# A change to a kernel

A Trainium2 kernel in raw Bass. Each change is traced through the code before it is run; then its result is given, and at the end why.

## The inputs

The reference program's inputs, by name, type and shape:

~~~text
x: float32 [10000, 128]
adj: float32 [10000, 10000]
L0_gnn_item_feat: float32 [10000, 128]
L0_gnn_W_item: float32 [128, 128]
L0_gnn_b_item: float32 [128]
L0_gnn_W_user: float32 [128, 128]
L0_gnn_b_user: float32 [128]
L1_gnn_W: float32 [128, 128]
L1_gnn_a: float32 [256, 1]
~~~

## The kernel

This version passes the check below. Parts that the changes do not touch are left out, as marked.

~~~python
from contextlib import ExitStack
import concourse.bass as bass
from concourse import mybir
ALU = mybir.AluOpType
ACT = mybir.ActivationFunctionType
F32 = mybir.dt.float32
U8 = mybir.dt.uint8
U32 = mybir.dt.uint32
AX_X = mybir.AxisListType.X
P = 128
D = 128
Q = 32
A = P // Q
IB = 512
TPB = IB // P
SB = 2 * IB
SPC = 8
# ... lines 18 to 22 left out
def resnorm_two_graph_layers(nc, x, adj, item, w_item, b_item, w_user, b_user, w_att, a_att, out):
    N = x.shape[0]
    NB = N // IB
# ... lines 26 to 35 stand in the diff
    HC = NC // 2
    RAW = 5
    HG = IB // Q // 2
    PW = 2 * SPC * Q
    UPB = NC
    HALVES = 2 * NC
    NK = (NB + 1) // 2
    KW = IB + TAIL
# ... lines 44 to 58 stand in the diff
        def sem(name):
            return ctx.enter_context(nc.semaphore(name))
        mask_dram = nc.dram_tensor("mask_scratch", [NB + 1, P, NC * WB], U32, kind="Internal").ap()
# ... lines 62 to 80 stand in the diff
        assert SPC * SB <= (NK - 1) * SB
        mask_out = sb("mask_out", [P, 2, SPC * IB], U8)
        packing = sb("packing", [P, 6 * WB], U32)
        packed = sb("packed", [P, 2, HC * WB], U32)
        area_p = sb("area_p", [P, 2 * NC * SB // 4])
# ... lines 86 to 104 stand in the diff
        w_fin = sb("w_fin", [P, OD])
        b_item_row = sb("b_item_row", [P, D])
        b_user_col = sb("b_user_col", [P, 1])
# ... lines 108 to 113 left out
        ts_row = sb("ts_row", [2 * TPB, P])
        t_max = sb("t_max", [P, NB + 2])
        t_part = sb("t_part", [P, 1])
# ... lines 117 to 126 stand in the diff
        std_o = sb("std_o", [P, 2 * TPB])
# ... lines 128 to 139 stand in the diff
        weights_loaded = sem("weights_loaded")
        constants_made = sem("constants_made")
        weights_turned = sem("weights_turned")
        weights_turned_sb = sem("weights_turned_sb")
        wa_product = sem("wa_product")
        wa_sb = sem("wa_sb")
        setup_products = sem("setup_products")
        z_right_made = sem("z_right_made")
        item_loaded = [sem(f"item_loaded{i}") for i in range(len(ITEM_GROUPS))]
# ... lines 149 to 151 left out
        vectors_sb = sem("vectors_sb")
        first_x_turned = sem("first_x_turned")
        w_item_turned = sem("w_item_turned")
        w_item_turned_sb = sem("w_item_turned_sb")
        item_turned = sem("item_turned")
# ... lines 157 to 163 stand in the diff
        mask_made = sem("mask_made")
# ... lines 165 to 170 left out
        x_turned = sem("x_turned")
        relu_done = sem("relu_done")
# ... lines 173 to 192 left out
        t_loaded = [sem("t_loaded0"), sem("t_loaded1")]
# ... lines 194 to 196 left out
        awh_loaded = [sem("awh_loaded0"), sem("awh_loaded1"), sem("awh_loaded2")]
        right_ready = sem("right_ready")
        s_loaded = [sem("s_loaded0"), sem("s_loaded1")]
        s_capped = sem("s_capped")
        f_ready = sem("f_ready")
# ... lines 202 to 207 left out
        step_contracted = sem("step_contracted")
# ... lines 209 to 230 left out
        last_rows_dve = sem("last_rows_dve")
# ... lines 232 to 252 stand in the diff
            return [(t, min(P, width - t * P)) for t in range(-(-width // P))]
        PARTS = [(0, IB // P), (IB // P, len(tiles_of(KW)))]
# ... lines 255 to 280 left out
        def load_items(eng, group, quarters):
            chunks = ITEM_GROUPS[group]
            n = steps_of(chunks[0])
            for a in quarters:
# ... lines 285 to 287 left out
                if n == SPC:
                    rows = rows.rearrange("(c j s) d -> j c (s d)", c=len(chunks), j=Q)
                    home = home.rearrange("p (c s) d -> p c (s d)", c=len(chunks))
# ... lines 291 to 296 stand in the diff
            blocks_in = x_in.rearrange("p (b f) -> p b f", f=Q)
            for a in quarters:
                cols = slice(a * Q, (a + 1) * Q)
                if width == IB:
                    src = x[bass.ds(k * IB, IB), cols].rearrange("(b i) f -> i b f", i=Q)
                    eng.dma_start(blocks_in[a * Q:(a + 1) * Q, :, :], src).then_inc(x_loaded, 16)
                else:
                    full = TAIL // Q
                    src = x[NB * IB:NB * IB + full * Q, cols].rearrange("(b i) f -> i b f", i=Q)
                    eng.dma_start(blocks_in[a * Q:(a + 1) * Q, 0:full, :], src).then_inc(x_loaded, 16)
                    rest = TAIL - full * Q
                    eng.dma_start(blocks_in[a * Q:a * Q + rest, full, :], x[N - rest:N, cols]).then_inc(x_loaded, 16)
        @block.sync
        def _(sp):
            sp.dma_start(w_in[:, 0, :], w_item).then_inc(w_item_loaded, 16)
            load_items(sp, 0, (0, 1))
            sp.dma_start(vectors[:, 0:D], b_item.rearrange("(a d) -> a d", a=1)).then_inc(vectors_loaded, 16)
            sp.dma_start(vectors[:, D:3 * D], a_att.rearrange("d a -> a d")).then_inc(vectors_loaded, 16)
            sp.dma_start(vectors[:, 3 * D:4 * D], b_user.rearrange("(a d) -> a d", a=1)).then_inc(vectors_loaded, 16)
            for group in range(1, len(ITEM_GROUPS)):
# ... lines 317 to 323 stand in the diff
                    load_adjacency(sp, k, u, width, (0, 1))
                    if u == RAW and first:
                        sp.dma_start(w_in[:, 1, :], w_user).then_inc(weights_loaded, 16)
                        sp.dma_start(x_in, x[0:IB, :].rearrange("(p t) d -> p (t d)", t=TPB)).then_inc(first_x_loaded, 16)
# ... lines 328 to 332 left out
            def load_x1(k):
                if not is_first(k):
                    sp.wait_ge(residual2_added, k)
                sp.dma_start(x1_in.rearrange("p (t d) -> p t d", d=D),
                             x1_dram[bass.ds(k * SB, SB), :].rearrange("(t p) d -> p t d", p=P)).then_inc(x1_loaded, 16)
            def load_t(part):
                for lo in ((0,) if part == 0 else (Q, 2 * Q)):
                    n = min(STEPS, lo + Q) - lo
# ... lines 341 to 353 stand in the diff
            load_mask(1, 1)
            sp.wait_ge(t_stored_dram, 16 * (NB - 2))
# ... lines 356 to 367 left out
            sp.wait_ge(half_turned, last + HALVES)
            sp.wait_ge(s_stored_dram, 16 * (NB + 1))
# ... lines 370 to 376 stand in the diff
                        load_mask(k + 2, par)
                    load_x1(k + 1)
# ... lines 379 to 387 left out
        def _(pool):
            nc.gpsimd.memset(ones[:, :], 1.0).then_inc(constants_made, 1)
            nc.gpsimd.memset(ident, 0.0).then_inc(constants_made, 1)
# ... lines 391 to 401 stand in the diff
            nc.gpsimd.memset(t_max[:, :], LOWEST).then_inc(constants_made, 1)
            pool.wait_ge(constants_made, 4)
            nc.gpsimd.affine_select(out=drop_last[:, :], in_=ident, compare_op=ALU.not_equal, fill=-1.0, base=1 - P,
                                    pattern=[[0, P]], channel_multiplier=1).then_inc(constants_made, 1)
# ... lines 406 to 440 stand in the diff
                for s in range(n):
                    mm = nc.tensor.matmul(h_banks[c % 2][s // 4][:, (s % 4) * D:(s % 4 + 1) * D],
                                          item_t[:, c % 2, s * P:(s + 1) * P], w_t[:, 0, :], start=True, stop=True)
                mm.then_inc(h_product, 1)
            def keep_busy(bank, n):
                for _ in range(n):
                    nc.tensor.matmul(bank[:, 0:P], ones[:, :], ones[:, :], start=True, stop=True)
            pe.wait_ge(constants_made, 1)
            for a in range(A):
                rows = slice(a * Q, (a + 1) * Q)
                nc.tensor.matmul((banks[0], banks[1], banks[3], banks[6])[a][:, 0:2 * P], ones[rows, :],
                                 ones[rows, None, :].to_broadcast([Q, 2, P]), start=True, stop=True, tile_position=(a * Q, 0))
# ... lines 453 to 465 stand in the diff
                if 1 <= c < NC - 1:
# ... lines 467 to 470 left out
            def weight_products(c):
                if c == 4:
                    pe.wait_ge(h_ready, NC)
                    pe.wait_ge(weights_loaded, 16 * 2)
                    for n in (1, 2):
                        mm = nc.tensor.transpose(ps_weights[n - 1][:, 0:D], w_in[:, n, :], ident)
                    mm.then_inc(weights_turned, 1)
# ... lines 478 to 488 stand in the diff
                    pe.wait_ge(constants_made, 7)
                    nc.tensor.matmul(ps_setup[1][:, 0:D], drop_last[:, :], w_in[:, 2, :], start=True, stop=True).then_inc(setup_products, 1)
            def z_rows(k, width):
# ... lines 492 to 499 left out
                mm.then_inc(z_rows_ready, 1)
            def scores_back(k):
                pe.wait_ge(scores_made, k + 1)
# ... lines 503 to 527 stand in the diff
                    else:
                        if c == 2:
                            z_rows(k - 1, IB)
# ... lines 531 to 545 stand in the diff
                    pe.wait_ge(exp_done, k)
                for t, m in tiles_of(width):
# ... lines 548 to 554 stand in the diff
                    if first and b % SG == 0:
# ... lines 556 to 568 stand in the diff
                        pe.wait_ge(x1_summed, NB + 1)
                        for t in range(TPB):
                            mm = nc.tensor.matmul(ps_top[:, 0:1], x1_acc[:, t * P:(t + 1) * P], ones[:, 0:1],
                                                  start=t == 0, stop=t == TPB - 1)
                        mm.then_inc(x1_sum_product, 1)
# ... lines 574 to 586 left out
            last_products(1)
# ... lines 588 to 598 stand in the diff
                steps = steps_of(c)
                groups = HG if half == 0 or width == IB else TG - HG
# ... lines 601 to 608 left out
            def residual(k, width):
                dve.wait_ge(relu_done, k + 1)
                nc.vector.tensor_tensor(yz[:, 0:width], yz[:, 0:width], x_t[:, 0:width], ALU.add).then_inc(residual_added, 1)
            def x_transposed(k, width):
# ... lines 613 to 619 stand in the diff
                nc.vector.transpose(x_t[:, 0:width], x_in[:, 0:width]).then_inc(x_turned, 1)
# ... lines 621 to 691 left out
            for c in range(NC):
                if c == NC - 3:
# ... lines 694 to 700 stand in the diff
                    last = nc.vector.tensor_tensor(h[:, c * SPC + 4 * q:c * SPC + 4 * q + m, :],
# ... lines 702 to 708 stand in the diff
                    if not (first and c == 0):
                        half_transposed(k, c, 0, width)
                    if not first or c >= 2:
                        pack2(*two)
                    if not (first and c == 0):
                        half_transposed(k, c, 1, width)
                    if not first or c >= 2:
                        pack3(*two)
                    if not first or c >= 1:
                        pack1(*one)
                    if first and c == 5:
                        dve.wait_ge(weights_turned, 1)
                        for n in (1, 2):
                            last = nc.vector.tensor_copy(w_t[:, n, :], ps_weights[n - 1][:, 0:D])
# ... lines 723 to 735 stand in the diff
                        x_transposed(k, width)
                    if not first:
                        if c == 4:
                            row_stats1(k - 1, IB)
                        if c == 5:
                            scores(k - 1, IB)
                            normed(k - 1, IB)
                        if c == 6:
                            summed(k - 1, IB)
# ... lines 745 to 773 left out
            nc.vector.tensor_scalar(shift[:, 1:2], top, 1.0 - SLOPE, None, ALU.mult).then_inc(shifts_made, 1)
            def capped(k):
                dve.wait_ge(s_loaded[0 if is_first(k) else 1], 16)
# ... lines 777 to 788 stand in the diff
                dve.wait_ge(x1_sum_product, 1)
                nc.vector.tensor_scalar(not_last[:, :], ident[:, P - 1:P], -1.0, 1.0, ALU.mult, ALU.add).then_inc(empty_steps, 1)
# ... lines 791 to 824 left out
            def scales2(k, width):
                nt = len(tiles_of(width))
                dve.wait_ge(norm2_deviations, k + 1)
                nc.vector.reciprocal(rstd_o[:, 0:nt], std_o[:, 0:nt]).then_inc(norm2_steps, 1)
# ... lines 829 to 835 stand in the diff
                for c in range(NC):
                    if first and c == Q // SPC:
# ... lines 838 to 856 left out
                    if first and c == 0:
# ... lines 858 to 860 left out
                        pack1(NB, NC - 1, TW)
                        pack2(NB, NC - 1, TW)
# ... lines 863 to 869 stand in the diff
                    if first and c == 7:
                        empty_rows()
                    if not first:
                        if c == 2:
                            reciprocals_of(k - 1, SB)
                        if c == 4:
                            row_stats2(k - 1, SB)
                        if c == 5:
# ... lines 878 to 883 stand in the diff
                n, mine, order = hi - lo, slice(lo * D, hi * D), range(lo, hi)
                per_bank = 2 if part == 0 else n
                dve.wait_ge(last_product, part + 1)
# ... lines 887 to 934 left out
        def _(act):
# ... lines 936 to 940 left out
            for c in range(NC):
                act.wait_ge(item_turned, c + 1)
                if c in (2, 4, 6):
# ... lines 944 to 950 stand in the diff
                    last = nc.scalar.copy(turned[:, 4 * q:4 * q + m, :], item_banks[c % 2][q][:, 0:m * P].rearrange("p (s q) -> p s q", s=m))
                last.then_inc(item_turned_sb, 1)
# ... lines 953 to 964 left out
            def loads_ahead(k, c, nxt):
                for u in (c + RAW - 1, c + RAW):
                    if u < UPB:
                        load_adjacency(act, k, u, IB if nxt else TW, (2, 3))
                        if u == RAW and is_first(k):
# ... lines 970 to 980 stand in the diff
                if not is_first(k):
# ... lines 982 to 987 left out
            def scores_out(k):
# ... lines 989 to 992 left out
                nc.scalar.copy(ts_row[:, :], ps_tst[0:2 * TPB, 0:P]).then_inc(scores_sb, 1)
# ... lines 994 to 1007 stand in the diff
                            deviations(k - 1, IB)
                        if c == 6:
                            x1_stored(k - 1)
                        if c == 8:
# ... lines 1012 to 1035 stand in the diff
                nc.scalar.activation(c_col[:, lo:hi], t, ACT.Exp, bias=shift[:, 1:2], scale=-(1.0 - SLOPE)).then_inc(columns_made, 1)
# ... lines 1037 to 1040 left out
            def right_factors(lo, hi):
                for g in range(lo // SG, -(-hi // SG)):
                    n = min(hi, (g + 1) * SG)
                    for b in range(g * SG, n):
                        nc.scalar.activation(awh[:, b, 0:D - 1], awh[:, b, 0:D - 1], ACT.Copy, scale=ab_col[:, b:b + 1])
                    nc.scalar.copy(awh[:, g * SG:n, D - 1:D], ab_col[:, g * SG:n, None]).then_inc(right_ready, 1)
# ... lines 1047 to 1055 left out
            columns(1)
# ... lines 1057 to 1068 stand in the diff
                if not first:
# ... lines 1070 to 1149 left out
~~~

## The check

Each version is built for the chip and then run in the instruction-level simulator with its race detector on. The run must end, and the outputs must be finite and agree with the reference within bounds. A version can fail by a data race, a semaphore race, a deadlock, NaN or inf, wrong values, a read of memory that it has not written, or a refusal by the build. The simulator fills memory that was never written with NaN and refuses most reads of bytes that still belong to an earlier tile.

## Change 1, to the kernel above

~~~diff
--- before.py
+++ after.py
@@ -26,10 +26,12 @@
     TAIL = N - NB * IB
     TG = -(-TAIL // Q)
     TW = TG * Q
-    STEPS = -(-N // P)
+    STEPS = N // P
+    LEFT = N - STEPS * P
+    TILES = STEPS + 1
     WIN = STEPS * Q
-    BASE = [0, WIN, 2 * WIN, N - WIN]
-    DUP = 3 * WIN - BASE[3]
+    BASE = [a * WIN for a in range(A)]
+    GROUPS = (NB + 1) // A
     NC = -(-STEPS // SPC)
     LS = STEPS - (NC - 1) * SPC
     NP = NB * IB + IB
@@ -44,15 +46,17 @@
     TZ = D + 2
     OD = D + 1
     SG = 4
-    SGROUPS = -(-STEPS // SG)
+    RGROUPS = -(-TILES // SG)
     S1 = 64
     SPLIT = STEPS - 2 * SPC
     ITEM_GROUPS = [(0,), (1,), (2,)] + [(c, c + 1) for c in range(3, NC - 1, 2)] + [(NC - 1,)]
     WB = IB // 4
-    assert NC % 2 == 0 and NB % 2 == 1 and UPB % RAW == 0 and 0 < DUP < P and TG > HG and NK == NC
+    assert NC % 2 == 0 and NB % 2 == 1 and UPB % RAW == 0 and 0 < LEFT <= Q and (NB + 1) % A == 0 and GROUPS == NK // 2 and TG > HG and NK == NC
     assert TAIL == 2 * P + 16 and S1 % SG == 0 and BASE[3] + S1 * Q <= NB * IB and BASE[3] + Q * Q <= (NB - 2) * IB
     def steps_of(c):
         return SPC if c < NC - 1 else LS
+    def tiles_of_h(c):
+        return SPC if c < NC - 1 else LS + 1
     with ExitStack() as ctx:
         def sb(name, shape, dt=F32):
             return ctx.enter_context(nc.sbuf_tensor(name, shape, dt))
@@ -62,19 +66,20 @@
         x1_dram = nc.dram_tensor("x1_scratch", [NP, D], F32, kind="Internal").ap()
         t_dram = nc.dram_tensor("t_scratch", [1, NP], F32, kind="Internal").ap()
         s_dram = nc.dram_tensor("s_scratch", [1, NP], F32, kind="Internal").ap()
-        area_h = sb("area_h", [P, STEPS * D])
+        area_h = sb("area_h", [P, TILES * D])
         h = area_h[:, :].rearrange("p (s d) -> p s d", d=D)
         uw = SPC * SB // 4
         unpacked = area_h[:, 0:2 * uw].bitcast(U32).rearrange("p (b s w) -> p b s w", b=2, s=SPC)
         sums, quot, relu_p, exp_n, x1_in = (area_h[:, 2 * uw + i * SB:2 * uw + (i + 1) * SB] for i in range(5))
-        assert 2 * uw + 5 * SB <= STEPS * D
+        f_left = area_h[:, 2 * uw + 5 * SB:2 * uw + 5 * SB + IB]
+        assert 2 * uw + 5 * SB + IB <= TILES * D
         raw_words = RAW * HG * PW
         area_r = sb("area_r", [P, raw_words])
         raw = area_r[:, :].rearrange("p (r g w) -> p r g w", r=RAW, g=HG)
-        awh = area_r[:, 0:STEPS * D].rearrange("p (s d) -> p s d", d=D)
+        awh = area_r[:, 0:TILES * D].rearrange("p (s d) -> p s d", d=D)
         F0 = raw_words - NP
         f_row = area_r[:, F0:F0 + NP]
-        assert F0 >= STEPS * D
+        assert F0 >= TILES * D
         adj_t = sb("adj_t", [P, 2, SPC * IB])
         prob = adj_t[:, :, :].rearrange("p b (s w) -> p (b s) w", w=SB)
         prob_late = f_row[:, 0:SPC * SB].rearrange("p (s w) -> p s w", w=SB)
@@ -86,19 +91,25 @@
         packed_in = area_p[:, :].bitcast(U32).rearrange("p (b c w) -> p b c w", b=2, c=NC)
         item_t = area_p[:, 0:2 * SPC * D].rearrange("p (b w) -> p b w", b=2)
         vectors = area_p[0:1, 2 * SPC * D:2 * SPC * D + 4 * D]
+        left_t = area_p[:, 4 * SPC * IB // 4:4 * SPC * IB // 4 + IB]
+        raw_left = area_p[:, 4 * SPC * IB // 4 + IB:4 * SPC * IB // 4 + 2 * IB].rearrange("p (g w) -> p g w", w=Q)
+        left_mask = sb("left_mask", [P, GROUPS * IB], U8)
         area_s = sb("area_s", [P, 4, IB])
         x_in = area_s[:, 0, :]
         x_t, yz = area_s[:, 1, :], area_s[:, 2, :]
         x1_rows = area_s[:, 3, :].rearrange("p (t d) -> p t d", d=D)
+        prob_left = area_s[:, 2, :]
         o_out = area_s[:, 0:2, :].rearrange("p b (t d) -> p (b t) d", d=D)
         bit_of = sb("bit_of", [P, SPC], U32)
-        bit_inv = sb("bit_inv", [P, STEPS])
+        bit_inv = sb("bit_inv", [P, TILES])
         table_warm = sb("table_warm", [P, 3])
         z_right = sb("z_right", [P, TZ])
         ident = z_right[:, 0:P]
         ones = sb("ones", [P, P])
         drop_last = sb("drop_last", [P, P])
         w_in = sb("w_in", [P, 3, D])
+        a_col, ab_col, c_col = (w_in[:, :, :].rearrange("p n d -> p (n d)")[:, i * TILES:(i + 1) * TILES] for i in range(3))
+        t_cols = drop_last[:, 0:3 * Q]
         w_t = sb("w_t", [P, 3, D])
         a_cols = sb("a_cols", [P, 2])
         w_ts = sb("w_ts", [P, 2])
@@ -117,10 +128,6 @@
         t_top = sb("t_top", [1, 1])
         shift = sb("shift", [P, 4])
         t_blocks = sb("t_blocks", [P, 3 * Q])
-        t_cols = sb("t_cols", [P, 3 * Q])
-        a_col = sb("a_col", [P, STEPS])
-        ab_col = sb("ab_col", [P, STEPS])
-        c_col = sb("c_col", [P, STEPS])
         den_inv = sb("den_inv", [P, 2 * TPB])
         stats = sb("stats", [P, 2 * TPB, 6])
         mv = sb("mv", [P, 2 * TPB, 2])
@@ -128,12 +135,13 @@
         rstd_o = sb("rstd_o", [P, 2 * TPB])
         mean_r = sb("mean_r", [P, 2 * TPB])
         banks = [ctx.enter_context(nc.psum_tensor(f"bank{i}", [P, IB], F32)) for i in range(8)]
-        acc1 = (banks[5], banks[0])
-        ps_z, ps_tst = banks[3:5], banks[2]
-        ps_weights = banks[0:2]
+        acc1 = (banks[5], banks[0], banks[1], banks[2])
+        ps_z, ps_tst = banks[3:5], banks[6]
+        ps_weights, ps_x, ps_wa = banks[3:5], banks[6], banks[7]
+        ps_w_item, ps_vectors = banks[6:8]
         item_banks = (banks[4:6], banks[2:4])
         h_banks = (banks[0:2], banks[6:8])
-        ps_setup = banks[6:8]
+        ps_setup = banks[3:5]
         acc2 = (banks[0:2], banks[2:4])
         ps_out = banks[4:7]
         ps_top = banks[7]
@@ -157,7 +165,13 @@
         item_turned_sb = sem("item_turned_sb")
         h_product = sem("h_product")
         h_ready = sem("h_ready")
-        h_cleared = sem("h_cleared")
+        left_cleared = sem("left_cleared")
+        left_loaded = sem("left_loaded")
+        left_turned = sem("left_turned")
+        left_masked = sem("left_masked")
+        left_contracted = sem("left_contracted")
+        left_f_copied = sem("left_f_copied")
+        left_weights_made = sem("left_weights_made")
         adj_loaded = [sem(f"adj_loaded{i}") for i in range(RAW)]
         half_turned = sem("half_turned")
         chunk_contracted = sem("chunk_contracted")
@@ -232,21 +246,21 @@
         last_row_act = sem("last_row_act")
         block = ctx.enter_context(nc.Block())
         def blocks(eng, body):
-            body(0, 0, IB, True)
-            body(1, 1, IB, False)
-            body(2, 0, IB, False)
-            with eng.Fori(3, NB - 1, 2) as k:
-                body(k, 1, IB, False)
-                body(k + 1, 0, IB, False)
-            body(NB, 1, TW, False)
+            for a in range(A):
+                body(a, a, IB, a == 0, 0)
+            with eng.Fori(1, GROUPS - 1) as g:
+                for a in range(A):
+                    body(A * g + a, a, IB, False, g)
+            for a in range(A):
+                body(NB + 1 - A + a, a, IB if a < A - 1 else TW, False, GROUPS - 1)
         def super_blocks(eng, body):
-            body(0, 0, SB, True)
-            body(1, 1, SB, False)
-            with eng.Fori(1, NK // 2 - 1) as half:
-                body(2 * half, 0, SB, False)
-                body(2 * half + 1, 1, SB, False)
-            body(NK - 2, 0, SB, False)
-            body(NK - 1, 1, KW, False)
+            body(0, 0, SB, True, 0)
+            body(1, 1, SB, False, 0)
+            with eng.Fori(1, NK // 2 - 1) as g:
+                body(2 * g, 0, SB, False, g)
+                body(2 * g + 1, 1, SB, False, g)
+            body(NK - 2, 0, SB, False, GROUPS - 1)
+            body(NK - 1, 1, KW, False, GROUPS - 1)
         def is_first(k):
             return isinstance(k, int) and k == 0
         def tiles_of(width):
@@ -291,6 +305,10 @@
                 else:
                     rows = rows.rearrange("(s j) d -> j s d", j=Q)
                 eng.dma_start(home, rows).then_inc(item_loaded[group], 16)
+            if n < SPC:
+                eng.wait_ge(left_cleared, 1)
+                for a in quarters:
+                    eng.dma_start(h[a * Q:a * Q + LEFT, STEPS, :], item[N - LEFT:N, :]).then_inc(item_loaded[group], 16)
         def load_x(eng, k, width, quarters):
             eng.wait_ge(x_turned, k)
             eng.wait_ge(half_turned, (k - 1) * HALVES + 2 * 6)
@@ -317,7 +335,7 @@
                 load_items(sp, group, (0, 1))
             for u in range(RAW):
                 load_adjacency(sp, 0, u, IB, (0, 1))
-            def block_loads(k, par, width, first):
+            def block_loads(k, a, width, first, g):
                 for u in range(UPB):
                     if first and u < RAW:
                         continue
@@ -341,13 +359,19 @@
                     for a in range(A):
                         src = t_dram[:, BASE[a] + lo * Q:BASE[a] + (lo + n) * Q].rearrange("o (s j) -> (o s) j", j=Q)
                         sp.dma_start(t_blocks[a * Q:a * Q + n, lo:lo + Q], src).then_inc(t_loaded[part], 16)
+                        if n < Q:
+                            sp.dma_start(t_blocks[a * Q + n:a * Q + n + 1, lo:lo + LEFT], t_dram[:, N - LEFT:N]).then_inc(t_loaded[part], 16)
             def load_right(part):
                 lo, hi = ((0, S1 // 2), (S1 // 2, S1), (S1, STEPS))[part]
                 for a in range(A):
                     rows = x1_dram[BASE[a] + lo * Q:BASE[a] + hi * Q, :]
                     sp.dma_start(awh[a * Q:(a + 1) * Q, lo:hi, :], rows.rearrange("(s j) d -> j s d", j=Q)).then_inc(awh_loaded[part], 16)
+                    if part == 2:
+                        sp.dma_start(awh[a * Q:a * Q + LEFT, STEPS, :], x1_dram[N - LEFT:N, :]).then_inc(awh_loaded[part], 16)
             last = NB * HALVES
             sp.wait_ge(h_ready, NC)
+            sp.wait_ge(left_contracted, GROUPS)
+            sp.wait_ge(left_masked, GROUPS)
             for half in range(2):
                 sp.wait_ge(masks_stored[half], 16 * 4)
             load_mask(0, 0)
@@ -370,7 +394,7 @@
             sp.dma_start(f_row[:, SB:NP], s_dram[:, SB:NP].to_broadcast([P, NP - SB])).then_inc(s_loaded[1], 16)
             for half in range(2):
                 sp.wait_ge(masks_stored[half], 16 * (NB + 1))
-            def layer2(k, par, width, first):
+            def layer2(k, par, width, first, g):
                 if not (isinstance(k, int) and k >= NK - 1):
                     if not (isinstance(k, int) and k >= NK - 2):
                         sp.wait_ge(mask_unpacked, (k + 1) * NC)
@@ -391,11 +415,13 @@
             pool.wait_ge(constants_made, 2)
             nc.gpsimd.affine_select(out=ident, in_=ident, compare_op=ALU.not_equal, fill=1.0, base=0,
                                     pattern=[[-1, P]], channel_multiplier=1).then_inc(constants_made, 1)
+            nc.gpsimd.memset(h[:, STEPS, :], 0.0).then_inc(left_cleared, 1)
+            nc.gpsimd.memset(raw_left, 0.0).then_inc(left_cleared, 1)
             for n in range(SPC):
                 bit = 1 << (SPC - 1 - n)
                 nc.gpsimd.memset(bit_of.bitcast(U8)[:, 4 * n:4 * n + 4], bit)
-                last = nc.gpsimd.memset(bit_inv[:, n:STEPS:SPC], 1.0 / bit)
-            last.then_inc(constants_made, 1)
+                nc.gpsimd.memset(bit_inv[:, n:STEPS:SPC], 1.0 / bit)
+            nc.gpsimd.memset(bit_inv[:, STEPS:TILES], 1.0).then_inc(constants_made, 1)
             nc.gpsimd.memset(eps_col[:, :], LN_EPS)
             nc.gpsimd.memset(x1_acc[:, :], 0.0)
             nc.gpsimd.memset(t_blocks[:, :], 0.0)
@@ -406,35 +432,43 @@
             pool.wait_ge(constants_made, 6)
             nc.gpsimd.affine_select(out=drop_last[:, :], in_=drop_last[:, :], compare_op=ALU.not_equal, fill=0.0, base=2 - 2 * P,
                                     pattern=[[1, P]], channel_multiplier=1).then_inc(constants_made, 1)
-            whole = DUP // Q
-            pool.wait_ge(constants_made, 7)
-            nc.gpsimd.memset(bit_inv[3 * Q:P, 0:whole], 0.0).then_inc(constants_made, 1)
-            pool.wait_ge(constants_made, 8)
-            nc.gpsimd.memset(bit_inv[3 * Q:3 * Q + DUP % Q, whole:whole + 1], 0.0).then_inc(constants_made, 1)
-            pool.wait_ge(constants_made, 9)
-            pool.wait_ge(h_ready, 1)
-            nc.gpsimd.memset(h[3 * Q:P, 0:whole, :], 0.0).then_inc(h_cleared, 1)
-            pool.wait_ge(h_cleared, 1)
-            nc.gpsimd.memset(h[3 * Q:3 * Q + DUP % Q, whole:whole + 1, :], 0.0).then_inc(h_cleared, 1)
-            def x_loads(k, par, width, first):
-                if not first:
-                    load_x(pool, k, IB if width == IB else TW, range(A))
-            blocks(pool, x_loads)
+            def load_left(g):
+                pool.wait_ge(left_cleared, 2)
+                if not is_first(g):
+                    pool.wait_ge(left_turned, g)
+                for a in range(A):
+                    if a == A - 1 and isinstance(g, int) and g == GROUPS - 1:
+                        full = TAIL // Q
+                        src = adj[NB * IB:NB * IB + full * Q, N - LEFT:N].rearrange("(g i) w -> i g w", i=Q)
+                        pool.dma_start(raw_left[a * Q:(a + 1) * Q, 0:full, 0:LEFT], src).then_inc(left_loaded, 16)
+                        rest = TAIL - full * Q
+                        pool.dma_start(raw_left[a * Q:a * Q + rest, full, 0:LEFT], adj[N - rest:N, N - LEFT:N]).then_inc(left_loaded, 16)
+                    else:
+                        src = adj[bass.ds((A * g + a) * IB, IB), N - LEFT:N].rearrange("(g i) w -> i g w", i=Q)
+                        pool.dma_start(raw_left[a * Q:(a + 1) * Q, :, 0:LEFT], src).then_inc(left_loaded, 16)
+            def small_loads(k, a, width, first, g):
+                if first:
+                    pool.wait_ge(half_turned, 2)
+                else:
+                    load_x(pool, k, width, range(A))
+                if a == 0:
+                    load_left(g)
+            blocks(pool, small_loads)
         @block.tensor
         def _(pe):
             def item_transposes(c):
                 for group, chunks in enumerate(ITEM_GROUPS):
                     if c == chunks[0]:
-                        pe.wait_ge(item_loaded[group], 16 * A)
+                        pe.wait_ge(item_loaded[group], 16 * A if c < NC - 1 else 16 * 2 * A)
                 if c >= 2:
                     pe.wait_ge(item_turned_sb, c - 1)
                 order = ident.rearrange("p (a g j) -> p g a j", a=A, j=Q // SPC) if steps_of(c) == SPC else ident
-                for s in range(steps_of(c)):
+                for s in range(tiles_of_h(c)):
                     to = item_banks[c % 2][s // 4][:, (s % 4) * P:(s % 4 + 1) * P]
                     mm = nc.tensor.transpose(to, h[:, c * SPC + s, :], order)
                 mm.then_inc(item_turned, 1)
             def h_products(c):
-                n = steps_of(c)
+                n = tiles_of_h(c)
                 pe.wait_ge(item_turned_sb, c + 1)
                 if c >= 2:
                     pe.wait_ge(h_ready, c - 1)
@@ -453,13 +487,13 @@
             keep_busy(banks[1], 6)
             pe.wait_ge(constants_made, 3)
             pe.wait_ge(w_item_loaded, 16)
-            nc.tensor.transpose(ps_setup[0][:, 0:D], w_in[:, 0, :], ident).then_inc(w_item_turned, 1)
+            nc.tensor.transpose(ps_w_item[:, 0:D], w_in[:, 0, :], ident).then_inc(w_item_turned, 1)
             item_transposes(0)
             item_transposes(1)
             pe.wait_ge(vectors_loaded, 48)
-            nc.tensor.matmul(ps_setup[1][:, 0:D], ones[0:1, :], vectors[0:1, 0:D], start=True, stop=True)
+            nc.tensor.matmul(ps_vectors[:, 0:D], ones[0:1, :], vectors[0:1, 0:D], start=True, stop=True)
             for n, lo in enumerate((2 * D, D, 3 * D)):
-                mm = nc.tensor.matmul(ps_setup[1][:, D + n:D + n + 1], vectors[0:1, lo:lo + D], ones[0:1, 0:1], start=True, stop=True)
+                mm = nc.tensor.matmul(ps_vectors[:, D + n:D + n + 1], vectors[0:1, lo:lo + D], ones[0:1, 0:1], start=True, stop=True)
             mm.then_inc(vectors_spread, 1)
             pe.wait_ge(w_item_turned_sb, 1)
             for c in range(NC):
@@ -478,11 +512,11 @@
                 if c == 5:
                     pe.wait_ge(first_x_loaded, 16)
                     for t in range(TPB):
-                        mm = nc.tensor.transpose(banks[2][:, t * P:(t + 1) * P], x_in[:, t * D:(t + 1) * D], ident)
+                        mm = nc.tensor.transpose(ps_x[:, t * P:(t + 1) * P], x_in[:, t * D:(t + 1) * D], ident)
                     mm.then_inc(first_x_turned, 1)
                 if c == 6:
                     pe.wait_ge(weights_turned_sb, 1)
-                    nc.tensor.matmul(banks[3][:, 0:2], w_t[:, 2, :], a_cols[:, :], start=True, stop=True).then_inc(wa_product, 1)
+                    nc.tensor.matmul(ps_wa[:, 0:2], w_t[:, 2, :], a_cols[:, :], start=True, stop=True).then_inc(wa_product, 1)
                 if c == 7:
                     pe.wait_ge(wa_sb, 1)
                     nc.tensor.matmul(ps_setup[0][:, 0:2], ones[:, :], w_ts[:, :], start=True, stop=True)
@@ -503,25 +537,35 @@
                 if not is_first(k):
                     pe.wait_ge(scores_sb, k)
                 nc.tensor.transpose(ps_tst[0:2 * TPB, 0:P], ts_col[:, :, :].rearrange("p o t -> p (o t)"), ident).then_inc(scores_turned, 1)
-            def contract(k, par, width, first):
+            def left_products(k, g):
+                pe.wait_ge(left_turned, g + 1)
+                if not is_first(k):
+                    pe.wait_ge(relu_done, k)
+                for a in range(A):
+                    live = TAIL if a == A - 1 and isinstance(g, int) and g == GROUPS - 1 else IB
+                    rows = slice(a * Q, a * Q + LEFT)
+                    mm = nc.tensor.matmul(acc1[a][:, 0:live], h[rows, STEPS, :], left_t[rows, 0:live],
+                                          start=a > 0, stop=False, tile_position=(a * Q, 0))
+                mm.then_inc(left_contracted, 1)
+            def contract(k, a, width, first, g):
                 live = width if width == IB else TAIL
                 for c in range(NC):
                     if first:
                         pe.wait_ge(h_ready, c + 1)
-                        if c == 0:
-                            pe.wait_ge(h_cleared, 2)
                     pe.wait_ge(half_turned, k * HALVES + 2 * c + 2)
-                    if c == 0 and not (isinstance(k, int) and k < 2):
-                        pe.wait_ge(relu_done, k - 1)
+                    if c == 0 and a == 0 and not first:
+                        pe.wait_ge(relu_done, k - 3)
+                    if a == 0 and c == (NC - 1 if first else 4):
+                        left_products(k, g)
                     if c == (8 if first else 5):
                         pe.wait_ge(x_turned, k + 1)
                         if first:
                             pe.wait_ge(weights_turned_sb, 1)
-                        nc.tensor.matmul(acc1[par][:, 0:live], w_t[:, 1, :], x_t[:, 0:live], start=False, stop=False)
+                        nc.tensor.matmul(acc1[a][:, 0:live], w_t[:, 1, :], x_t[:, 0:live], start=False, stop=False)
                     for s in range(steps_of(c)):
-                        mm = nc.tensor.matmul(acc1[par][:, 0:live], h[:, c * SPC + s, :],
+                        mm = nc.tensor.matmul(acc1[a][:, 0:live], h[:, c * SPC + s, :],
                                               adj_t[:, c % 2, s * width:s * width + live],
-                                              start=(c == 0 and s == 0), stop=(c == NC - 1 and s == LS - 1))
+                                              start=(a == 0 and c == 0 and s == 0), stop=(c == NC - 1 and s == LS - 1))
                     mm.then_inc(chunk_contracted, 1)
                     if first:
                         weight_products(c)
@@ -531,15 +575,15 @@
                         if c == 7:
                             scores_back(k - 1)
             blocks(pe, contract)
-            keep_busy(ps_out[2], 4)
+            keep_busy(acc2[0][1], 4)
             z_rows(NB, TAIL)
-            keep_busy(ps_out[2], 10)
+            keep_busy(acc2[0][1], 10)
             pe.wait_ge(top_partial, 1)
             nc.tensor.transpose(ps_top[0:1, 0:P], t_part[:, :], ident).then_inc(top_turned, 1)
             pe.wait_ge(top_found, 1)
             nc.tensor.matmul(ps_top[:, P:P + 1], ones[0:1, :], t_top[0:1, 0:1], start=True, stop=True).then_inc(top_broadcast, 1)
             scores_back(NB)
-            keep_busy(ps_out[2], 15)
+            keep_busy(acc2[0][1], 15)
             def out_products(k, width):
                 pe.wait_ge(sums_sb, 2 * (k + 1))
                 if not is_first(k):
@@ -548,7 +592,15 @@
                     mm = nc.tensor.matmul(ps_out[t // 3][0:m, (t % 3) * OD:(t % 3 + 1) * OD], sums[:, t * P:t * P + m], w_fin[:, :],
                                           start=True, stop=True)
                 mm.then_inc(out_product, 1)
-            def layer2(k, par, width, first):
+            def left_products2(g):
+                pe.wait_ge(right_ready, RGROUPS)
+                pe.wait_ge(left_weights_made, g + 1)
+                for a in range(A):
+                    live = TAIL if a == A - 1 and isinstance(g, int) and g == GROUPS - 1 else IB
+                    rows = slice(a * Q, a * Q + LEFT)
+                    nc.tensor.matmul(acc2[a // 2][a % 2][:, 0:live], awh[rows, STEPS, :], prob_left[rows, 0:live],
+                                     start=a >= 2, stop=False, tile_position=(a * Q, 0))
+            def layer2(k, par, width, first, g):
                 if not (isinstance(k, int) and k < 2):
                     pe.wait_ge(sums_sb, 2 * (k - 1))
                 for b in range(STEPS):
@@ -556,13 +608,16 @@
                         pe.wait_ge(right_ready, b // SG + 1)
                     pe.wait_ge(weights_made, k * STEPS + b + 1)
                     now = prob_of(k, b)
-                    left = nc.tensor.matmul(acc2[par][0][:, 0:IB], awh[:, b, :], now[:, 0:IB], start=b == 0, stop=b == STEPS - 1)
+                    begins = par == 0 and b == 0
+                    if par == 0 and b == STEPS - 1:
+                        left_products2(g)
+                    left = nc.tensor.matmul(acc2[par][0][:, 0:IB], awh[:, b, :], now[:, 0:IB], start=begins, stop=b == STEPS - 1)
                     if isinstance(k, int) and k == NK - 1 and b >= SPLIT:
                         if b == STEPS - 1:
                             left.then_inc(last_contracted, 1)
                         continue
                     nc.tensor.matmul(acc2[par][1][:, 0:width - IB], awh[:, b, :], now[:, IB:width],
-                                     start=b == 0, stop=b == STEPS - 1).then_inc(step_contracted, 1)
+                                     start=begins, stop=b == STEPS - 1).then_inc(step_contracted, 1)
                     if b == 6 and not first:
                         out_products(k - 1, SB)
                     if first and b == 40:
@@ -588,11 +643,11 @@
         @block.vector
         def _(dve):
             dve.wait_ge(w_item_turned, 1)
-            nc.vector.tensor_copy(w_t[:, 0, :], ps_setup[0][:, 0:D]).then_inc(w_item_turned_sb, 1)
+            nc.vector.tensor_copy(w_t[:, 0, :], ps_w_item[:, 0:D]).then_inc(w_item_turned_sb, 1)
             dve.wait_ge(vectors_spread, 1)
-            nc.vector.tensor_copy(a_cols[:, :], ps_setup[1][:, D:D + 2])
-            nc.vector.tensor_copy(b_user_col[:, :], ps_setup[1][:, D + 2:D + 3])
-            nc.vector.tensor_copy(b_item_row[:, :], ps_setup[1][:, 0:D]).then_inc(vectors_sb, 1)
+            nc.vector.tensor_copy(a_cols[:, :], ps_vectors[:, D:D + 2])
+            nc.vector.tensor_copy(b_user_col[:, :], ps_vectors[:, D + 2:D + 3])
+            nc.vector.tensor_copy(b_item_row[:, :], ps_vectors[:, 0:D]).then_inc(vectors_sb, 1)
             dve.wait_ge(vectors_sb, 1)
             def half_transposed(k, c, half, width):
                 u = 2 * (c // 2) + half
@@ -613,7 +668,7 @@
                 if is_first(k):
                     dve.wait_ge(first_x_turned, 1)
                     nc.vector.tensor_copy(x_t.rearrange("p (i t) -> p i t", t=TPB),
-                                      banks[2][:, :].rearrange("p (t i) -> p i t", t=TPB)).then_inc(x_turned, 1)
+                                      ps_x[:, :].rearrange("p (t i) -> p i t", t=TPB)).then_inc(x_turned, 1)
                     return
                 dve.wait_ge(x_loaded, (0 if width == IB else 64) + 64 * k)
                 dve.wait_ge(residual_added, k)
@@ -694,7 +749,7 @@
                     half_transposed(0, 0, 0, IB)
                 if c == NC - 2:
                     half_transposed(0, 0, 1, IB)
-                n = steps_of(c)
+                n = tiles_of_h(c)
                 dve.wait_ge(h_product, c + 1)
                 for q in range(-(-n // 4)):
                     m = min(4, n - 4 * q)
@@ -702,7 +757,13 @@
                                                    h_banks[c % 2][q][:, 0:m * D].rearrange("p (s d) -> p s d", d=D),
                                                    b_item_row[:, None, :].to_broadcast([P, m, D]), ALU.add)
                 last.then_inc(h_ready, 1)
-            def transposes(k, par, width, first):
+            def left_transposed(k, g):
+                dve.wait_ge(left_loaded, 64 * (g + 1) + (16 if isinstance(g, int) and g == GROUPS - 1 else 0))
+                if not is_first(k):
+                    dve.wait_ge(left_contracted, g)
+                    dve.wait_ge(left_masked, g)
+                nc.vector.transpose(left_t, raw_left.rearrange("p g w -> p (g w)")).then_inc(left_turned, 1)
+            def transposes(k, a, width, first, g):
                 for c in range(NC):
                     one = (k, c - 1, width) if c >= 1 else (k - 1, NC - 1, IB)
                     two = (k, c - 2, width) if c >= 2 else (k - 1, NC + c - 2, IB)
@@ -723,13 +784,15 @@
                         last.then_inc(weights_turned_sb, 1)
                     if first and c == 7:
                         dve.wait_ge(wa_product, 1)
-                        nc.vector.tensor_copy(w_ts[:, :], banks[3][:, 0:2]).then_inc(wa_sb, 1)
+                        nc.vector.tensor_copy(w_ts[:, :], ps_wa[:, 0:2]).then_inc(wa_sb, 1)
                     if first and c == 9:
                         dve.wait_ge(setup_products, 1)
                         nc.vector.scalar_tensor_tensor(out=z_right[:, D:TZ], in0=ps_setup[0][:, 0:2], scalar=-1.0 / D, in1=w_ts[:, :],
                                                        op0=ALU.mult, op1=ALU.add)
                         nc.vector.tensor_copy(w_fin[:, 0:D], ps_setup[1][:, 0:D])
                         nc.vector.tensor_copy(w_fin[:, D:OD], ident[:, P - 1:P]).then_inc(z_right_made, 1)
+                    if a == 0 and c == (7 if first else 1):
+                        left_transposed(k, g)
                     if not first and c == 2:
                         residual(k - 1, IB)
                     if c == (6 if first else 3):
@@ -777,12 +840,12 @@
                 mine = f_row[:, 0:SB] if is_first(k) else f_row[:, bass.ds(k * SB, SB)]
                 nc.vector.tensor_scalar(mine, mine, shift[:, 2:3], None, ALU.min).then_inc(s_capped, 1)
             def ab_columns(part):
-                lo, hi = (0, Q) if part == 0 else (Q, STEPS)
+                lo, hi = (0, Q) if part == 0 else (Q, TILES)
                 dve.wait_ge(columns_made, part + 1)
                 nc.vector.tensor_tensor(ab_col[:, lo:hi], a_col[:, lo:hi], bit_inv[:, lo:hi], ALU.mult).then_inc(ab_made, 1)
             dve.wait_ge(shifts_made, 1)
             capped(0)
-            dve.wait_ge(constants_made, 9)
+            dve.wait_ge(constants_made, 7)
             ab_columns(0)
             unpack(0, 0, SB, 0, (SPC // 2, SPC))
             def empty_rows():
@@ -829,7 +892,7 @@
                 dve.wait_ge(norm2_steps, 2 * k + 1)
                 nc.vector.scalar_tensor_tensor(out=mean_r[:, 0:nt], in0=mv[:, 0:nt, 0:1].rearrange("p t o -> p (t o)"), scalar=-1.0,
                                                in1=rstd_o[:, 0:nt], op0=ALU.mult, op1=ALU.mult).then_inc(norm2_steps, 1)
-            def layer2(k, par, width, first):
+            def layer2(k, par, width, first, g):
                 if first:
                     dve.wait_ge(mask_made, NC * (NB + 1))
                 dve.wait_ge(f_ready, k + 1)
@@ -863,7 +926,7 @@
                         pack3(NB, NC - 1, TW)
                         summed(NB, TAIL)
                     if first and c == 1:
-                        dve.wait_ge(t_loaded[1], 16 * 2 * A)
+                        dve.wait_ge(t_loaded[1], 16 * 3 * A)
                         nc.vector.transpose(t_cols[:, Q:3 * Q], t_blocks[:, Q:3 * Q]).then_inc(t_cols_made, 1)
                     if first and c == 2:
                         ab_columns(1)
@@ -878,6 +941,13 @@
                             scales2(k - 1, SB)
                     if c == 6 and not (isinstance(k, int) and k == NK - 1):
                         capped(k + 1)
+                    if c == NC - 2 and par == 0:
+                        dve.wait_ge(left_f_copied, A * (g + 1))
+                        if not first:
+                            dve.wait_ge(step_contracted, k * STEPS)
+                        nc.vector.scalar_tensor_tensor(out=prob_left, in0=f_left, scalar=c_col[:, STEPS:TILES],
+                                                       in1=left_mask[:, g * IB:(g + 1) * IB] if isinstance(g, int) else left_mask[:, bass.ds(g * IB, IB)],
+                                                       op0=ALU.max, op1=ALU.mult).then_inc(left_weights_made, 1)
             super_blocks(dve, layer2)
             def last_part(part):
                 lo, hi = PARTS[part]
@@ -944,7 +1014,7 @@
                     load_adjacency(act, 0, (c - 2) // 2, IB, (2, 3))
                 if c >= 2:
                     act.wait_ge(h_product, c - 1)
-                n = steps_of(c)
+                n = tiles_of_h(c)
                 turned = item_t[:, c % 2, 0:n * P].rearrange("p (q s) -> p s q" if n == SPC else "p (s q) -> p s q", s=n)
                 for q in range(-(-n // 4)):
                     m = min(4, n - 4 * q)
@@ -970,11 +1040,11 @@
                             act.dma_start(w_in[:, 2, :], w_att).then_inc(weights_loaded, 16)
                     elif nxt:
                         load_adjacency(act, k + 1, u - UPB, nxt, (2, 3))
-            def relu(k, par, width):
+            def relu(k, a, width):
                 act.wait_ge(chunk_contracted, NC * (k + 1))
                 if not is_first(k):
                     act.wait_ge(z_rows_ready, k)
-                nc.scalar.activation(yz[:, 0:width], acc1[par][:, 0:width], ACT.Relu, bias=b_user_col[:, 0:1]).then_inc(relu_done, 1)
+                nc.scalar.activation(yz[:, 0:width], acc1[a][:, 0:width], ACT.Relu, bias=b_user_col[:, 0:1]).then_inc(relu_done, 1)
             def deviations(k, width):
                 nt = len(tiles_of(width))
                 act.wait_ge(norm1_moments, k + 1)
@@ -994,14 +1064,19 @@
                 act.wait_ge(scores_sb, k + 1)
                 act.dma_start(t_dram[:, bass.ds(k * IB, IB)].rearrange("o (t p) -> (o t) p", p=P), ts_row[0:TPB, :]).then_inc(t_stored_dram, 16)
                 act.dma_start(s_dram[:, bass.ds(k * IB, IB)].rearrange("o (t p) -> (o t) p", p=P), ts_row[TPB:2 * TPB, :]).then_inc(s_stored_dram, 16)
-            def layer1(k, par, width, first, nxt=IB):
+            def left_mask_made(g):
+                act.wait_ge(left_turned, g + 1)
+                mine = left_mask[:, g * IB:(g + 1) * IB] if isinstance(g, int) else left_mask[:, bass.ds(g * IB, IB)]
+                nc.scalar.activation(mine, left_t, ACT.Sign).then_inc(left_masked, 1)
+            def layer1(k, a, width, first, g):
+                nxt = 0 if width == TW else TW if isinstance(g, int) and g == GROUPS - 1 and a == A - 2 else IB
                 for c in range(NC):
                     if c % 2 == 1:
                         loads_ahead(k, c, nxt)
                     mask_chunk(k, c, width)
                     if not first:
                         if c == 0:
-                            relu(k - 1, 1 - par, IB)
+                            relu(k - 1, (a - 1) % A, IB)
                         if c == 1:
                             store_masks(k - 1, 1)
                         if c == 4:
@@ -1012,24 +1087,18 @@
                             scores_out(k - 1)
                     if c == HC + 1:
                         store_masks(k, 0)
+                    if a == 0 and c == (8 if first else 2):
+                        left_mask_made(g)
                     if isinstance(k, int) and k == NB and c == 7:
                         act.wait_ge(half_turned, k * HALVES + 2 * 8)
                         act.wait_ge(s_stored_dram, 16 * (NB - 2))
                         act.dma_start(f_row[:, 0:SB], s_dram[:, 0:SB].to_broadcast([P, SB])).then_inc(s_loaded[0], 16)
-            layer1(0, 0, IB, True)
-            layer1(1, 1, IB, False)
-            layer1(2, 0, IB, False)
-            with act.Fori(3, NB - 3, 2) as k:
-                layer1(k, 1, IB, False)
-                layer1(k + 1, 0, IB, False)
-            layer1(NB - 2, 1, IB, False)
-            layer1(NB - 1, 0, IB, False, TW)
-            layer1(NB, 1, TW, False, 0)
-            relu(NB, 1, TAIL)
+            blocks(act, layer1)
+            relu(NB, A - 1, TAIL)
             deviations(NB, TAIL)
             nc.scalar.activation(table_warm[:, 0:1], eps_col[:, :], ACT.Exp)
             def columns(part):
-                lo, hi = (0, Q) if part == 0 else (Q, STEPS)
+                lo, hi = (0, Q) if part == 0 else (Q, TILES)
                 act.wait_ge(t_cols_made, part + 1)
                 t = t_cols[:, lo:hi]
                 nc.scalar.activation(a_col[:, lo:hi], t, ACT.Exp, bias=shift[:, 0:1])
@@ -1057,12 +1126,19 @@
             act.wait_ge(ab_made, 2)
             act.wait_ge(awh_loaded[1], 16 * A)
             right_factors(Q, S1)
-            act.wait_ge(awh_loaded[2], 16 * A)
-            right_factors(S1, STEPS)
+            act.wait_ge(awh_loaded[2], 16 * 2 * A)
+            right_factors(S1, TILES)
             f_part(1)
-            def layer2(k, par, width, first):
+            def layer2(k, par, width, first, g):
                 nt = len(tiles_of(width))
                 w = nt * D
+                if par == 0:
+                    if not first:
+                        act.wait_ge(left_weights_made, g)
+                    for a in range(A):
+                        rows, lo = slice(a * Q, (a + 1) * Q), g * 2 * SB + a * IB
+                        mine = f_row[rows, lo:lo + IB] if isinstance(g, int) else f_row[rows, bass.ds(lo, IB)]
+                        nc.scalar.copy(f_left[rows, :], mine).then_inc(left_f_copied, 1)
                 if isinstance(k, int) and k == NK - 1:
                     return
                 act.wait_ge(step_contracted, STEPS * (k + 1))
~~~

### Trace

1. Hunks in order.
- Constants: `STEPS = N // P`, `LEFT`, `TILES`, `BASE`, `GROUPS`, `RGROUPS`.
- Memory: `area_h` and `awh` gain a tile. `f_left` lies in `area_h`; `left_t` and `raw_left` in `area_p`; `prob_left` in the `yz` quarter. `left_mask` is new. `a_col`, `ab_col`, `c_col` move into `w_in`, and `t_cols` into `drop_last`.
- PSUM: `acc1` is banks 5, 0, 1, 2, `ps_tst` is 6, and the setup banks move.
- Semaphores: `left_*` replace `h_cleared`.
- Loops: `blocks` runs four blocks per group, `super_blocks` passes `g`.
- Loads: item, t and x1 leftovers, and `load_left` on the Pool queue.
- PE: `left_products`, `left_products2`, new start flags.
- Vector: `left_transposed` and the `prob_left` write.
- Scalar: `left_mask_made`, `blocks(act, layer1)`, and the `f_left` copies.

2. Sizes. The asserts fit NC = 10, NK = 10, NB = 19, N = 10000. Then STEPS = 78, LEFT = 16, TILES = 79, LS = 6, GROUPS = 5, TW = 288, WIN = 2496. Four windows cover 9984 rows and 16 remain. `area_p` has 2*10*1024/4 = 5120 words, and `raw_left` ends at 4096 + 1024 = 5120. `f_left` ends at 4096 + 5120 + 512 = 9728, below 10112. F0 = 20480 - 10240 = 10240, above 10112. All three fit.

3. SBUF space, in bytes per partition.
- Large tensors: `area_h` 40448, `area_r` 81920, `adj_t` 32768, `mask_out` 8192, `packing` 3072, `packed` 5120, `area_p` 20480, `left_mask` 2560, `area_s` 8192. They sum to 202752.
- The visible small tensors add about 7.4 KB, and lines 108 to 113 are left out (`x1_acc` among them, probably 2 KB).
- That is near 212250 against about 212992 usable.

Net growth is 512 + 2560 + 4 - 1320 = 1756. The total cannot be closed exactly, so a small risk of refusal remains.

4. Item leftovers. For the last group each quarter issues two DMAs, so the total is 16*2*4 = 128, as `16 * 2 * A` asks. The leftover DMAs wait `left_cleared` 1, whose first increment is the memset of `h[:, STEPS, :]`. `tiles_of_h(9)` is 7 and index 72 + 6 = 78 is the leftover tile. The unused rows come from zeros. Closed.

5. Does raw adjacency arrive once per group? `left_loaded` gains 64 per group, and 80 in the last, where a = 3 splits in two. The Vector engine waits `64 * (g + 1)` plus 16 at g = 4. The Pool engine waits `left_turned` g before overwriting `raw_left`. `left_t` is overwritten only after `left_contracted` g and `left_masked` g. SP waits both at GROUPS before `load_mask` reuses `area_p`. These counts agree.

6. Accumulation in layer 1. At k = 0, a = 0, the first matmul starts bank 5; at c = 9 `left_products` adds to it with start False and starts banks 0, 1, 2. Blocks 1 to 3 then never start, so they add to the leftover sums. The Trainium skill's page on PSUM says first_mm clears a whole bank over the written quadrants, and M = 128 covers all four. The four row tiles go to four different banks, so its row-tile collision does not arise among them. For k = 4, `pe.wait_ge(relu_done, k)` covers the reads of the old banks, and bank 5 waits `relu_done` k - 3 = 1. For a = 3 of the last group live is 272 in both places.

7. Moved setup banks. `ps_weights` in 3 and 4 is written after `h_ready` NC, so item transposes are finished there. `ps_setup` reuses 3 and 4 at c = 7, after `weights_turned_sb` at c = 6. `ps_x` in 6 is read before `x_turned`, awaited at c = 8, and `ps_tst` follows in block 1. `keep_busy(acc2[0][1])` uses bank 1, read by `relu(18)`; `z_rows(18)` in block 19 consumes that result, though its waits are left out. No visible conflict.

8. Deadlock in layer 1? Scalar at c = 2 waits `left_turned` from Vector c = 1; Vector there needs Pool loads, which wait `half_turned` of block k - 1 at c = 5 and `x_turned` k. PE needs `left_turned` at c = 4. No cycle appears. `nxt` gives TW for block 18 and 0 for 19, as before.

9. t and x1 leftovers. For lo = 64, n = 14, and partition a*32 + 14 lands after the transpose in column 78. DMAs number 4 + 4 + 4 = 12, matching `16 * 3 * A`. `awh_loaded[2]` totals eight DMAs. `right_factors(64, 79)` ends at 20 groups, equal to RGROUPS. `c_col` is covered for the Vector engine by `ab_columns(1)` at c = 2.

10. Layer 2 on PE. At k even, b = 77, `left_products2` starts banks 2 and 3 and adds to 0 and 1. For k = 2 the old contents of 2 and 3 were read before `sums_sb` 4, which `out_products(1)` awaits at b = 6. Rewriting `prob_left` waits `step_contracted` k*78, whose last increment follows the earlier left matmuls in order. This holds.

11. Who writes the bytes that the new `f_left` copies read? At k = 0, g = 0 the columns are lo = a*512, so a = 2 and 3 read `f_row[:, 1024:2048]`, super block 1. Vector only caps them (`capped(1)` at c = 6), announced by `s_capped`. The per-super-block `f_ready`, which Vector awaits as `dve.wait_ge(f_ready, k + 1)`, points to the Scalar engine's `f_part` as the writer of the factors. Its definition, four lines, is left out.

12. Is that write ordered with the copies? The printed order is `f_part(1)`, then the `layer2` definition. In its first trip `if not first: act.wait_ge(left_weights_made, g)` is skipped, and `nc.scalar.copy(f_left[rows, :], mine)` is issued. Nothing printed between them waits on `f_ready`. Columns 0 to 1023 are safe: `ab_made` 2 comes from Vector after it awaited `f_ready` 1. Columns 1024 to 2047 have no such chain.

13. Does being on one engine close it? Both instructions sit on the Scalar queue. The Trainium skill's Vector engine page states that a same-engine read after write is not made safe by the pipeline drain, and reports a stale ScalarE accumulator output used by the next op as its scale. The kernel keeps to this elsewhere: Vector waits its own `norm2_steps`, `shifts_made` and `vectors_sb`. So issue order does not close it. The later `left_weights_made` g wait at k = 2 concerns the previous group, and cannot order `f_part(3)` either.

14. Could the copies stall DVE for ever? Vector reaches `capped(1)` at c = 6 and needs `left_f_copied` only at c = 8, so no cycle forms.

15. Weighing. The counts, start flags and bank reuse hold. The unordered Scalar write and read of `f_row[:, 1024:2048]` is present on every schedule, at the first trip of layer 2. The tight space total is possible but unproved. The forecast is a data race on `f_row`, with doubt left because the `f_part` body is unseen.

Verdict before the run: it fails with a data race (chance of passing: 36 in 100).

### Result

The version failed with a data race.

~~~text
RaceCondition: Single-core race (core 0)
READ(area_r) without proper synchronization with prior op WRITE(area_r) which is Activation instruction #910, but this READ is only synchronized with Activation instructions through #870.
Prior Instruction I-10282 : ACT Activation wait:S[s_capped]>=2 out=[dt.float32@area_r_set+11264:[[20480, 128], [1, 1024]]] in=[dt.float32@area_r_set+11264:[[20480, 128], [1, 1024]], dt.float32@shift_set+1:[[4, 128], [1, 1]], 0.8, 0] func=ActivationFunctionType.Exp  update:S[f_ready]++1
Current Instruction I-10285 : ACT TensorCopy out=[dt.float32@area_h_set+656384:[[10112, 32], [1, 512]]] in=[dt.float32@area_r_set+1321984:[[20480, 32], [1, 512]]]  update:S[left_f_copied]++1
~~~

## Trying a fix

Steps 11 to 13 found this fault. The prior write is `f_part(1)`'s Exp, which takes `s_capped` 2 and covers `area_r` words 11264 to 12287, super block 1 of `f_row`. The read is the a = 2 copy into `f_left`. A wait on `f_ready` at k + 2 must precede the copies.

~~~diff
--- before.py
+++ after.py
@@ -1136,4 +1136,5 @@
                     if not first:
                         act.wait_ge(left_weights_made, g)
+                    act.wait_ge(f_ready, k + 2)
                     for a in range(A):
                         rows, lo = slice(a * Q, (a + 1) * Q), g * 2 * SB + a * IB
~~~

With par 0, k is 2 * g and the copies read super blocks k and k + 1, so count k + 2 covers both. The last group asks for 10 with NK = 10. `capped(k + 1)` runs at c = 6 and Vector needs the copies only at c = 8, so no cycle shows. The risks are a later `f_part` placed differently in the left-out lines, which could deadlock, and a second fault hidden in layer 2. No space is added. Chance of passing: 77 in 100.

The patched version passed the check.

The run confirms in the simulator that waiting `f_ready` at k + 2 cures the race and forms no deadlock; the patched version was not run on a chip. The patch keeps the whole change. The a = 0 and a = 1 copies read super block k alone, yet also wait for k + 1. A wait for k + 1 before the a = 0 copy and one for k + 2 before the a = 2 copy would hold each copy only for what it reads; that form was not run.

## Why change 1 failed

The deciding rule comes from the message and from the Trainium skill's Vector engine page: issue order on one engine does not order a read after a write. Before the change, the printed wait for the factors was the Vector engine's `dve.wait_ge(f_ready, k + 1)`; the Scalar engine's new copies had none.

Harm on the chip is unclear. The Vector page measured stale same-engine reads, including a ScalarE case, but says one intervening Vector op removes them. Here the a = 0 and a = 1 copies stand between the Exp and the a = 2 copy, but they are ScalarE instructions, so that result cannot be carried over to them without a measurement.

The trace in hindsight. The forecast was right, by the right cause. Steps 11 to 13 decided it. Step 3 is false: "Net growth is 512 + 2560 + 4 - 1320 = 1756". The old `STEPS` was `-(-N // P)` = 79, so `area_h` and `bit_inv` did not grow. Step 1 is false on the same point: it says "`area_h` and `awh` gain a tile", but `TILES` equals the old `STEPS`, so both keep their 79 tiles. The removed tensors are 384 + 3 * 316 = 1332, so the growth is 2560 - 1332 = 1228. Steps 3 and 11 rested on left-out lines: the small tensors, and the `f_part` body, whose place and length are not printed. The message confirms that body's write and its `f_ready` increment. The patched version keeps the same allocations, so the space doubt is settled for the build, and the step 14 stall is settled in the simulator.

To carry over. When a new copy reads a buffer that an earlier instruction on the same engine wrote, find, for every column read, a wait on an increment of the writer or of a later compute instruction on its engine, a chain of waits that leads back to one (as `ab_made` does for columns 0 to 1023), or an explicit drain between the two, including the first trip where a guard such as `if not first:` skips the other wait.
